# A change to a kernel

A Trainium2 kernel in raw Bass. Each change is traced through the code before it is run; then its result is given, and at the end why.

## The inputs

From the reference program:

~~~python
kernel_name = 'mk_rec_standalone_d1_rec_r8_f56a24'
_drawn_inputs = setup_inputs
def setup_inputs(seed: int=0):
    np.random.seed(seed)
    _w = jnp.asarray
    def _rec_inputs():
        import jax
        import jax.numpy as jnp
        _rk = jax.random.key(seed)
        r_users = jax.random.randint(jax.random.fold_in(_rk, 1), (1024,), 19, 49991, jnp.int32)
        return r_users
    r_users = _rec_inputs()
    def _L0_rec_setup():
        import jax, jax.numpy as jnp
        import numpy as np
        NUM_USERS = 6250
        NUM_ITEMS = 12500
        N_NODES = NUM_USERS + NUM_ITEMS
        NNZ = 250000
        LATENT = 64
        MINI = 16
        N_LAYERS = 3
        BATCH = 1024
        def _propagate(all_emb, rows, cols, vals):
            acc = all_emb
            x = all_emb
            for _ in range(N_LAYERS):
                x = jax.ops.segment_sum(vals[:, None] * x[cols], rows, num_segments=N_NODES)
                acc = acc + x
            return acc / (N_LAYERS + 1)
        def _upsample_nearest(x):
            idx = jnp.arange(LATENT) * MINI // LATENT
            return x[:, idx]
        key = jax.random.key(seed)
        ks = jax.random.split(key, 10)
        return {'emb_user': 0.1 * jax.random.normal(ks[0], (NUM_USERS, LATENT), jnp.float32), 'emb_item': 0.1 * jax.random.normal(ks[1], (NUM_ITEMS, LATENT), jnp.float32), 'bias_user': jnp.zeros((NUM_USERS, 1), jnp.float32), 'bias_item': jnp.zeros((NUM_ITEMS, 1), jnp.float32), 'mm_emb_user': 0.1 * jax.random.normal(ks[2], (NUM_USERS, MINI), jnp.float32), 'mm_emb_item': 0.1 * jax.random.normal(ks[3], (NUM_ITEMS, MINI), jnp.float32), 'graph_vals': jax.random.uniform(ks[4], (NNZ,), jnp.float32) / 32.0, 'users': jax.random.randint(ks[5], (BATCH,), 0, NUM_USERS, jnp.int32), 'graph_rows': jax.random.randint(ks[6], (NNZ,), 0, N_NODES, jnp.int32), 'graph_cols': jax.random.randint(ks[7], (NNZ,), 0, N_NODES, jnp.int32)}
    _L0_rec_all = _L0_rec_setup()
    _L0_rec_in = {k: v for k, v in _L0_rec_all.items() if k in ('emb_user', 'emb_item', 'bias_user', 'bias_item', 'mm_emb_user', 'mm_emb_item', 'graph_vals', 'graph_rows', 'graph_cols')}
    del _L0_rec_all
    return {'r_users': r_users, 'L0_rec_emb_user': _L0_rec_in['emb_user'], 'L0_rec_emb_item': _L0_rec_in['emb_item'], 'L0_rec_bias_user': _L0_rec_in['bias_user'], 'L0_rec_bias_item': _L0_rec_in['bias_item'], 'L0_rec_mm_emb_user': _L0_rec_in['mm_emb_user'], 'L0_rec_mm_emb_item': _L0_rec_in['mm_emb_item'], 'L0_rec_graph_vals': _L0_rec_in['graph_vals'], 'L0_rec_graph_rows': _L0_rec_in['graph_rows'], 'L0_rec_graph_cols': _L0_rec_in['graph_cols']}
def setup_inputs(seed=0):
    import zlib
    import numpy as np
    out = dict(_drawn_inputs(seed))
    spreads = {'L0_rec_bias_user': (0.0, 0.44), 'L0_rec_bias_item': (0.0, 0.1)}
    factors = {'L0_rec_emb_user': 8.0,
     'L0_rec_emb_item': 8.0,
     'L0_rec_mm_emb_user': 8.0,
     'L0_rec_mm_emb_item': 8.0,
     'L0_rec_graph_vals': 8.0}
    for name, (base, spread) in spreads.items():
        noise = np.random.default_rng([zlib.crc32(name.encode()), seed]).standard_normal(out[name].shape)
        drawn = base * np.exp(spread * noise) if base else spread * noise
        out[name] = jnp.asarray(drawn.astype(out[name].dtype))
    for name, factor in factors.items():
        out[name] = (out[name] * factor).astype(out[name].dtype)
    return out
~~~

## The kernel

This version passes the check below. Parts that the changes do not touch are left out, as marked.

~~~python
import itertools
from contextlib import ExitStack
import concourse.bass as bass
from concourse import mybir
FP32 = mybir.dt.float32
BF16 = mybir.dt.bfloat16
I32 = mybir.dt.int32
U16 = mybir.dt.uint16
U8 = mybir.dt.uint8
ALU = mybir.AluOpType
ACT = mybir.ActivationFunctionType
AX = mybir.AxisListType
P = 128
USERS, ITEMS, F, MINI = 6250, 12500, 64, 16
NODES = USERS + ITEMS
NNZ = 250000
BATCH = 1024
LAYERS = 3
TILES = -(-NODES // P)
LOG_N = 18
WIDE = (1 << LOG_N) // P
LOG_WIDE = LOG_N - 7
T = 1960
LAST_E = NNZ - (P - 1) * T
EVEN_P = (P - 1) // 16 * 16
FILL_ROW = 255 * P
LIFT = 24
SENTINEL = -float(1 << 100)
SUPERS = -(-TILES // 2)
BLOCK = 4
CHUNK = P * BLOCK
RUNS = TILES + 2
PAD = BLOCK - 1
PER_SUPER = PAD * (RUNS - 1) + CHUNK - 1
REAL = -(-(NNZ + SUPERS * PER_SUPER) // CHUNK)
DUMMIES = REAL * CHUNK - NNZ
EXTRA = DUMMIES - SUPERS * PER_SUPER
NEVER = 1.0e6
HALF = 64
ROWS_M = 3 * HALF
MWIDE = 16 * ROWS_M
CHUNKS_M = 4 * ROWS_M
SKIP = CHUNKS_M - REAL
CH0 = SKIP // 16 * 16
CHUNKS = CHUNKS_M - CH0
BODIES = CHUNKS // 16
DUOS = CHUNKS // 2
P0 = CH0 // 4
B_FIRST = (2 * HALF * 1024 - DUMMIES) // WIDE
B_EDGE = 2 * HALF * 1024 - DUMMIES - B_FIRST * WIDE
B_LEN = (HALF - B_FIRST) * WIDE
assert CH0 % 4 == 0 and BODIES * 16 == CHUNKS and 0 < B_EDGE < WIDE
PIECE_P = [(P0, HALF, HALF + P0), (HALF, 2 * HALF, 0), (2 * HALF, ROWS_M, 2 * HALF)]
UB = 64
MOST_BLOCKS = (NNZ + SUPERS * (PAD * TILES + PAD)) // BLOCK
UNITS = -(-(MOST_BLOCKS + TILES * UB) // UB)
IU = 8
ITERS = -(-UNITS // IU)
ITERS += ITERS % 2
GOTS = 4
LOADS = [-(-(ITERS - g) // GOTS) for g in range(GOTS)]
UNITS = ITERS * IU
UCOLS = -(-UNITS // P)
POSTS = UNITS * UB
ROW = BLOCK * F + BLOCK // 2
HROW = ROW // 2
assert POSTS % P == 0 and (POSTS // P) % 4 == 0
HG = 14
PAIRS = HG // 2
HIST = T // HG
assert HIST * HG == T and HIST % 2 == 0
VALUES = TILES + 1
PASSES = [(k, [j for j in range(k - 1, -1, -1) if j >= 7] if k > LOG_WIDE else [],
           [j for j in range(k - 1, -1, -1) if j < 7 or k <= LOG_WIDE]) for k in range(1, LOG_N + 1)]
PLACE_ONE = {9: 0, 10: 1, 0: 2, 1: 3, 2: 4, 3: 5, 4: 6, 5: 7, 6: 8, 7: 9, 8: 10}
PLACE_TWO = {16: 0, 17: 1, 11: 2, 12: 3, 13: 4, 14: 5, 15: 6, 9: 7, 10: 8, 7: 9, 8: 10}
STEPS, TURN = [], {}
# ... lines 78 to 83 left out
SORT_STEPS = len(STEPS)
TURNED = [sum(t <= n for t in TURN) for n in range(SORT_STEPS + 1)]
AT = [(n + TURNED[n]) % 2 for n in range(SORT_STEPS + 1)]
OWN_MASK = [t + 1 for t in TURN]
SUBS = [n - sum(m < n for m in OWN_MASK) for n in range(SORT_STEPS + 1)]
WITHIN = {2: 0, 3: 1, 4: 2, 5: 3, 6: 4, 7: 5, 8: 6, 0: 7, 1: 8}
UTILES = -(-USERS // P)
U_LANES = USERS - (UTILES - 1) * P
I_FIRST = UTILES * P - USERS
I_TILES = (NODES // P) - UTILES
I_LAST = NODES - (NODES // P) * P
SIDE = ITEMS // 2
SIDE_TILES = [(USERS + a * SIDE) // P for a in range(2)]
SIDE_LANES = [USERS + a * SIDE - t * P for a, t in enumerate(SIDE_TILES)]
SIDE_TURNS = SIDE_TILES[1] - SIDE_TILES[0] + 1
GROUPS = [(q, min(q + 4, SIDE_TURNS)) for q in range(0, SIDE_TURNS, 4)]
PIECES = [(0, 24), (24, SIDE_TURNS)]
TOT_DONE = 1 + 2 * len(PIECES)
assert SIDE_TILES[1] + SIDE_TURNS == TILES
SPLIT = 21
SPLITS = TILES // SPLIT
assert SPLITS * SPLIT == TILES
PARTS = 3
XT = PARTS * F
NB = 500
MT = BATCH // P
AHEAD = [3, 4, 4]
SLOT = [[0, 1, 2, 0, 1, 2, 0, 1]] + 2 * [[0, 1, 2, 3, 0, 1, 2, 3]]
SINCE = [[next(b for b in range(1, 9) if of[(d - b) % 8] == of[d]) for d in range(8)] for of in SLOT]
RATINGS = [(c, min(NB, SIDE - c)) for c in range(0, SIDE, NB)]
def build(nc, users, emb_u, emb_i, bias_u, bias_i, mm_u, mm_i, vals, rows, cols, out):
    lanes_d = nc.dram_tensor("lanes_d", [1, CHUNKS_M * CHUNK], BF16)
    dummies_d = nc.dram_tensor("dummies_d", [1, B_LEN], I32)
    runs_d = nc.dram_tensor("runs_d", [1, CHUNKS_M * P], BF16)
    posts = nc.dram_tensor("posts", [POSTS + CHUNKS * P, ROW], FP32)
    unit_map = nc.dram_tensor("unit_map", [P, UCOLS], I32)
    user_rows = nc.dram_tensor("user_rows", [P * UTILES, F], FP32)
    out_v = out.rearrange("(p m) (a n) -> p m a n", m=MT, a=2)
    posts_flat = posts.rearrange("r w -> (r w)")
    with ExitStack() as ctx:
        def sb(name, shape, dt):
            return ctx.enter_context(nc.sbuf_tensor(name, shape, dt))
        def sem(name):
            return ctx.enter_context(nc.semaphore(name))
# ... lines 128 to 130 left out
        ring = sb("ring", [P, 10400], FP32)
# ... lines 132 to 134 left out
        xflat = store[:, :].bitcast(BF16)
# ... lines 136 to 154 left out
        def table(a, n, rows_=SUPERS):
            return total[0:rows_, a:a + n]
        W = RUNS + 1
# ... lines 158 to 179 left out
        dflat = dparts[:, :, :, :].rearrange("p s k x -> p (s k x)")
# ... lines 181 to 185 left out
        hot = [of[:, a:a + 1024].bitcast(BF16).rearrange("p (k e) -> p k e", k=2)
               for of, a in ((ring, 2048), (ring, 3072), (new, 0), (new, 1024))]
# ... lines 188 to 193 left out
        rhot = ring[:, 8816:9840].bitcast(BF16).rearrange("p (k e) -> p k e", k=2)
        found = ring[:, 9840:9856].rearrange("p (h e) -> p h e", h=2)
# ... lines 196 to 206 left out
        lows = [ring[:, 5136 + s * 1024:5136 + (s + 1) * 1024].bitcast(BF16).rearrange("p (k e) -> p k e", k=2) for s in range(2)]
        lanes_t = [got[s].rearrange("p u w -> p (u w)").bitcast(BF16).rearrange("p (u w) -> p u w", u=IU)[:, :, 4 * F:2 * HROW] for s in range(GOTS)]
        lanes_c = [ring[:, 9232 + s * 8:9240 + s * 8].bitcast(BF16).rearrange("p (u e) -> p u e", e=2) for s in range(2)]
        spread = [ring[:, (4112, 9248)[s]:(4112, 9248)[s] + 1024].bitcast(BF16).rearrange("p (q l g) -> p q l g", q=2, g=8) for s in range(2)]
        rated = new[:, 0:MT * 2 * NB].rearrange("p (m a n) -> p m a n", m=MT, a=2)
        sides = ring[:, 0:SIDE_TURNS * 2 * F].rearrange("p (q a f) -> p q a f", a=2, f=F)
        user_sums = ring[:, 6400:6400 + UTILES * F]
# ... lines 214 to 220 left out
        iota_l = sb("iota_l", [P, P], FP32)
# ... lines 222 to 225 left out
        earlier = sb("earlier", [P, SUPERS], FP32)
        ones_f = sb("ones_f", [P, P], FP32)
        zeros = sb("zeros", [P, RUNS], FP32)
        nothing = sb("nothing", [P, 512], BF16)
        wide_lane = sb("wide_lane", [P, P, 8], BF16)
        turn_i = sb("turn_i", [P, 8], I32)
        gray_i = sb("gray_i", [P, 1], I32)
        place_i = sb("place_i", [P, 2], I32)
# ... lines 234 to 243 left out
        psum = ctx.enter_context(nc.psum_tensor("psum", [P, 8, 512], FP32))
        joint = psum[0:SUPERS, 0, 0:TILES]
        above = psum[0:SUPERS, 1, 0:1]
        ahead_p = psum[0:SUPERS, 2, 0:TILES]
        per_tile = psum[:, 3, 0:TILES]
        dturn = [psum[:, 4, 0:SUPERS], psum[0:RUNS - P, 5, 0:SUPERS]]
        masks = [psum[:, 2 * b:2 * b + 2, :].rearrange("p a c -> p (a c)").bitcast(I32) for b in range(2)]
        mmasks = [psum[:, 3 * b:3 * b + 3, :].rearrange("p a c -> p (a c)").bitcast(I32) for b in range(2)]
        s_const = sem("s_const")
        s_blank = sem("s_blank")
# ... lines 254 to 303 left out
        s_found = sem("s_found")
        s_looked = sem("s_looked")
# ... lines 306 to 312 left out
        s_sent = sem("s_sent")
        s_msg = sem("s_msg")
        s_added = sem("s_added")
        s_scat = [sem(f"s_scat{h}") for h in range(2)]
        s_got = [sem(f"s_got{s}") for s in range(GOTS)]
        s_spread = sem("s_spread")
# ... lines 319 to 343 left out
        def of_side(a, g):
            first, last = GROUPS[g]
            lo = max(first * P, SIDE_LANES[a])
            hi = min(last * P, SIDE_LANES[a] + SIDE)
            return lo - first * P, hi - first * P, lo - SIDE_LANES[a], hi - SIDE_LANES[a]
        def copy_side(engine_copy, a, g):
            lo, hi, to, end = of_side(a, g)
            rows_a = slice(a * F, (a + 1) * F)
            return engine_copy(items_t[rows_a, to:end], psum[rows_a, g % 4, lo:hi])
        def pair(of, bit, way):
            at = (PLACE_ONE if way == 1 else PLACE_TWO)[bit]
            v = of[:, 0:WIDE].rearrange("p (a w c) -> p a w c", w=2, c=1 << at)
            return [v[:, :, 0, :]], [v[:, :, 1, :]]
        def bank_of(of, b):
            return of[:, b * 512:(b + 1) * 512].rearrange("p (i q) -> p i q", q=4)
        def bank_turned(b, way):
            if way == "out":
                return psum[:, 4 + b, :].rearrange("p (i q) -> p i q", q=4)
            return psum[:, 4 + b, :].rearrange("p (q i) -> p i q", q=4)
        def bank_natural(bank):
            return bank.rearrange("p (q m z) -> p q z m", q=4, z=4)
        def merged(of, bit, way):
            if way == 2 and bit == 10:
                cuts = ((0, WIDE, WIDE // 2), (WIDE, MWIDE, HALF))
            elif way == 2:
                cuts = ((0, MWIDE, 512 if bit == 9 else 1 << (bit - LOG_WIDE)),)
            else:
                cuts = ((0, MWIDE, 1 << WITHIN[bit]),)
            views = [of[:, a:b].rearrange("p (a w c) -> p a w c", w=2, c=c) for a, b, c in cuts]
            return [v[:, :, 0, :] for v in views], [v[:, :, 1, :] for v in views]
        def group(of, g):
            if g == 2:
                return [of[:, WIDE:MWIDE].rearrange("p (k o s) -> p o k s", o=2, s=HALF)]
            return [of[:, 0:WIDE].rearrange("p (o k s) -> p o k s", o=2, s=P)[:, :, :, g * HALF:(g + 1) * HALF]]
        def by_row(of, p):
            if p == 2 * HALF:
                return of[:, WIDE:MWIDE].rearrange("p (k o s) -> p s o k", o=2, s=HALF)
            s, n = (HALF + P0, HALF - P0) if p == P0 else (0, HALF)
            return of[:, 0:WIDE].rearrange("p (o k s) -> p s o k", o=2, s=P)[:, s:s + n, :, :]
        MSTEPS_HIGH = [16, 15, 14, 13, 12, 11, 10, 9]
        MSTEPS_LOW = [8, 7, 6, 5, 4, 3, 2, 1, 0]
        TURNS = 2 * (LOG_N - LOG_WIDE)
        KEY_SORTED = SORT_STEPS + 4 * TURNS
        KEY_M1 = KEY_SORTED + 6
        KEY_HIGH = KEY_M1 + 2 + len(MSTEPS_HIGH)
        KEY_M2 = KEY_HIGH + 6
        KEY_LOW = KEY_M2 + len(MSTEPS_LOW)
        KEY_M3 = KEY_LOW + 6
        LOAD_HIGH = SORT_STEPS + 2 + len(MSTEPS_HIGH)
        LOAD_LOW = LOAD_HIGH + len(MSTEPS_LOW)
# ... lines 394 to 399 left out
        AT_SORTED = AT[SORT_STEPS]
        MASKS_SORTED = SUBS[SORT_STEPS]
        AT_M1 = 1 - AT_SORTED
        AT_HIGH = (AT_M1 + 1 + len(MSTEPS_HIGH)) % 2
        AT_M2 = 1 - AT_HIGH
        AT_LOW = (AT_M2 + len(MSTEPS_LOW)) % 2
        AT_M3 = 1 - AT_LOW
        AHEADS = SORT_STEPS + 1 + len(MSTEPS_HIGH) + len(MSTEPS_LOW)
        block = ctx.enter_context(nc.Block())
        @block.sync
        def _(sp):
# ... lines 411 to 428 left out
            for a, b in ((0, per // 4), (per // 4, per // 2), (per // 2, 3 * per // 4), (3 * per // 4, per)):
                sp.dma_start(posts_v[:, a:b, :], blank.rearrange("p (o w) -> p o w", o=1).broadcast_to([P, b - a, 4 * ROW])).then_inc(s_zeroed, 16)
            sp.wait_ge(s_uword, 1)
            sp.dma_start(unit_map[:, :], unit_word[:, :]).then_inc(s_umap, 16)
# ... lines 433 to 458 left out
                def runs(i, h):
                    sp.wait_ge(s_rhot, i * 4 + (2 * h + 2))
                    sp.sem_inc(s_sppace, 1)
                    sp.dma_start(runs_r[h], runs_d[0:1, bass.ds(i * (16 * P) + (CH0 + h * 8) * P, 8 * P)].broadcast_to([P, 8 * P])).then_inc(s_drow[h], 16)
                def lanes(i, final):
                    for h in range(2):
                        if layer == 0 and not (final and h == 1):
                            runs(i + h, 1 - h)
                        for b in range(2):
                            sp.wait_ge(s_hots, i * 8 + (layer * DUOS + h * 4 + b * 2 + 2))
                            sp.sem_inc(s_sppace, 1)
                            sp.dma_start(idx[b], lanes_d[0:1, bass.ds(i * (16 * CHUNK) + (CH0 + h * 8 + b * 4) * CHUNK, 4 * CHUNK)].broadcast_to([P, 4 * CHUNK])).then_inc(s_idx[b], 16)
# ... lines 471 to 480 left out
                def load(i, g):
                    t = i * GOTS + (layer * ITERS + g)
                    sp.wait_ge(s_digits, t + 1)
                    sp.sem_inc(s_sppace, 1)
                    sp.dma_start(got[g], posts_flat[bass.ds(i * (GOTS * IU * UB * ROW) + g * IU * UB * ROW, IU * UB * ROW)].rearrange(
                        "(u p w) -> p u w", u=IU, w=HROW)).then_inc(s_got[g], 16)
# ... lines 487 to 504 left out
        def _(act):
# ... lines 506 to 510 left out
            def ahead(n):
                if n:
                    act.wait_ge(s_load, n)
                else:
                    act.wait_ge(s_vals, 48)
                    act.wait_ge(s_blank, 4)
                if TURNED[n]:
                    act.wait_ge(s_lturn, 4 * TURNED[n])
                nc.scalar.activation(loads[1 - AT[n]][:, 0:WIDE], loads[AT[n]][:, 0:WIDE], ACT.Copy).then_inc(s_ahead, 1)
            def mask_of(n):
                act.wait_ge(s_greater, SUBS[n] + 1)
                if n >= 2:
                    act.wait_ge(s_load, n - 1)
                nc.scalar.activation(masks[n % 2].bitcast(FP32), greater[SUBS[n] % 2], ACT.Relu).then_inc(s_mask, 1)
            def bring_keys(n):
                for b in range(2):
                    act.wait_ge(s_turned, 8 * (TURNED[n] - 1) + b + 1)
                    nc.scalar.activation(bank_of(keys[AT[n]], b), bank_turned(b, TURN[n]), ACT.Copy).then_inc(s_key, 1)
            def bring_loads(n):
                act.wait_ge(s_load, n)
                for b in range(4):
                    act.wait_ge(s_turned, 8 * (TURNED[n] - 1) + 4 + b + 1)
                    nc.scalar.activation(bank_of(loads[AT[n]], b), bank_turned(b, TURN[n]), ACT.Copy).then_inc(s_lturn, 1)
# ... lines 534 to 547 left out
            def ahead_m(n, at):
                act.wait_ge(s_load, n)
                nc.scalar.activation(loads[1 - at], loads[at], ACT.Copy).then_inc(s_ahead, 1)
# ... lines 551 to 569 left out
            def cast_one(layer, q):
                a, b = q * SPLIT, (q + 1) * SPLIT
                nc.scalar.activation(xparts[:, a:b, 0, :], new3[:, a:b, :], ACT.Copy).then_inc(s_x1, 1)
            def cast_two(layer, q):
                a, b = q * SPLIT, (q + 1) * SPLIT
                act.wait_ge(s_xr, layer * SPLITS + q + 1)
                nc.scalar.activation(xparts[:, a:b, 1, :], rest[q % 2], ACT.Copy).then_inc(s_x2, 1)
            for layer in range(LAYERS):
# ... lines 578 to 585 left out
                with act.Fori(0, BODIES) as i:
                    for n in range(16):
# ... lines 588 to 590 left out
                        if n % 2 == 0:
                            act.wait_ge(s_added, i * 8 + (layer * DUOS + n // 2 + 5))
                        for b in range(BLOCK):
                            of = msg[:, n, b // 2 * HROW + b % 2 * F:b // 2 * HROW + b % 2 * F + F]
# ... lines 595 to 598 left out
                def convert(i, g):
                    s, t = g % 2, i * GOTS + (layer * ITERS + g)
                    act.wait_ge(s_got[g], i * 16 + (layer * LOADS[g] + 1) * 16)
                    act.wait_ge(s_unit, t + 1)
                    nc.scalar.activation(lanes_c[s], lanes_t[g], ACT.Copy).then_inc(s_laned, 1)
                    nc.scalar.activation(high[s], got_high[g], ACT.Copy).then_inc(s_copied, 1)
                    for k, scale in enumerate((2.0 ** -15, 2.0 ** -23)):
                        last = nc.scalar.activation(digits[s][:, k, :].rearrange("p (u w) -> p u w", u=IU), got_byte[g][k],
                                                    ACT.Copy, scale=scale)
                    last.then_inc(s_digits, 1)
# ... lines 609 to 613 left out
            for g in range(len(GROUPS)):
                act.wait_ge(s_turns, g + 1)
                copy_side(lambda to, of: nc.scalar.activation(to, of, ACT.Copy), 0, g).then_inc(s_side[0], 1)
            act.wait_ge(s_uemb, 16 * MT)
            nc.scalar.activation(ustage, who_emb.rearrange("p m (o f) -> p m o f", o=1).broadcast_to([P, MT, 2, F]),
# ... lines 619 to 626 left out
        def _(pool):
# ... lines 628 to 637 left out
            def greater_of(n):
                k, j, way = STEPS[n]
                low, high = pair(keys[AT[n]], j, way)
                if n:
                    pool.wait_ge(s_key, n + 4 * TURNED[n])
                if j == k - 1 and k <= LOG_WIDE:
                    pool.wait_ge(s_flipped, k)
                if SUBS[n] >= 2:
                    pool.wait_ge(s_mask, SUBS[n] - 1)
                nc.gpsimd.tensor_tensor(greater[SUBS[n] % 2].rearrange("p (a c) -> p a c", c=low[0].shape[2]), low[0], high[0],
                                        ALU.subtract).then_inc(s_greater, 1)
# ... lines 649 to 668 left out
            for m in range(MT):
                pool.indirect_dma_start(
                    out=who_bias[:, m:m + 1], out_offset=None, in_=bias_u[:, :],
                    in_offset=bass.IndirectOffsetOnAxis(ap=who_i[:, 0, m:m + 1], axis=0)).then_inc(s_whobias, 16)
            pool.wait_ge(s_urows, 16)
            for m in range(MT):
                pool.indirect_dma_start(
                    out=who_emb[:, m, :], out_offset=None, in_=user_rows[:, :],
                    in_offset=bass.IndirectOffsetOnAxis(ap=who_i[:, 3, m:m + 1], axis=0)).then_inc(s_uemb, 16)
        @block.vector
        def _(dve):
            chain = [0]
            def link(ins):
                chain[0] += 1
                ins.then_inc(s_dve, 1)
                dve.wait_ge(s_dve, chain[0])
# ... lines 685 to 704 left out
            link(nc.vector.tensor_scalar(gray_i[:, :], place_i[:, 0:1], 1, None, ALU.logical_shift_right))
            nc.vector.tensor_scalar(ident[:, :], iota_l[:, :], lane_f[:, 0:1], None, ALU.is_equal)
            nc.vector.tensor_scalar(earlier[:, :], iota_l[:, 0:SUPERS], lane_f[:, 0:1], None, ALU.is_gt).then_inc(s_ready, 1)
            nc.vector.tensor_copy(wide_lane[:, :, :], iota_l[:, :].rearrange("p (l o) -> p l o", o=1).broadcast_to([P, P, 8]))
            nc.vector.tensor_scalar(lane_f[:, 1:2], lane_f[:, 0:1], float(P), None, ALU.add)
            nc.vector.tensor_scalar(late[:, :], lane_f[:, 0:1], float(SUPERS - 1), NEVER, ALU.is_equal, ALU.mult)
            nc.vector.tensor_scalar(edges[:, 0:1], lane_f[:, 0:1], 256.0, 256.0 + RUNS - 1, ALU.mult, ALU.add)
# ... lines 712 to 728 left out
            link(nc.vector.tensor_copy(col_b, bits_b))
            def hot_group(i, s, first):
                if not first:
                    dve.wait_ge(s_hotused, i * 2 + (s - 1))
                of = [b[:, bass.ds(i * (2 * HG) + s * HG, HG)].rearrange("p (g o c) -> p g o c", o=1, c=2) for b in (col_b, row_b)]
                split = SUPERS * HG
                for x, a, n in ((0, 0, SUPERS), (1, split, VALUES)):
                    last = nc.vector.tensor_tensor(hots[s][:, a:a + n * HG].rearrange("p (g v c) -> p g v c", g=PAIRS, c=2),
                                                   of[x].broadcast_to([P, PAIRS, n, 2]),
                                                   value_no[:, 0:n, :].rearrange("p (o v) c -> p o v c", o=1).broadcast_to([P, PAIRS, n, 2]),
                                                   ALU.is_equal)
                last.then_inc(s_hot, 1)
# ... lines 741 to 761 left out
            small = mini.rearrange("p t (f o) -> p (t f) o", o=1)
            nc.vector.tensor_tensor(new4, new4, small.broadcast_to([P, TILES * MINI, F // MINI]), ALU.add).then_inc(s_x0, 1)
            dve.wait_ge(s_hotused, HIST)
            link(nc.vector.memset(incl, 0.0))
# ... lines 766 to 839 left out
            def flips(k, n):
# ... lines 841 to 855 left out
                last.then_inc(s_flipped, 1)
            def compare(n, keyed, low, high, low_to, high_to, mask, inplace=False):
                if n:
                    dve.wait_ge(s_key, keyed)
# ... lines 860 to 871 left out
            def short_runs(v):
                if len(v.shape) > 3 or v.shape[2] < 512:
                    return v
                if v.shape[1] > 1:
                    return v.rearrange("p a (x c) -> p x a c", c=256)
                return v.rearrange("p a (y x c) -> p x (a y) c", y=2, c=256)
            def follow(aheads, low_v, high_v, low_vto, high_vto, mask):
                dve.wait_ge(s_ahead, aheads)
                for v, to, m in zip(high_v, low_vto, mask):
                    nc.vector.copy_predicated(short_runs(to), short_runs(m), short_runs(v))
                for v, to, m in zip(low_v, high_vto, mask):
                    last = nc.vector.copy_predicated(short_runs(to), short_runs(m), short_runs(v))
                last.then_inc(s_load, 1)
            def mask_at(n):
                return masks[n % 2].rearrange("p (a c) -> p a c", c=pair(keys[0], *STEPS[n][1:])[0][0].shape[2])
# ... lines 887 to 899 left out
            def move_values(n):
# ... lines 901 to 915 left out
                else:
                    m = m.rearrange("p a (o c) -> p a o c", o=1).broadcast_to([P, WIDE // 2 // c, 2, c])
                nc.vector.copy_predicated(to, m, of).then_inc(s_load, 1)
            def bring(n):
                dve.wait_ge(s_greater, SUBS[n])
# ... lines 921 to 951 left out
            for b in range(6):
                dve.wait_ge(s_turned, TN_M1 + b + 1)
                of, to = psum[:, 6 + b % 2, :], keys[AT_M1][:, b * 512:(b + 1) * 512]
                if b < 4:
                    of, to = bank_natural(of), to.rearrange("p (q z m) -> p q z m", q=4, z=4)
                nc.vector.tensor_scalar(to, of, -1.0 / (1 << LIFT) if b < 4 else 1.0, None, ALU.mult).then_inc(s_key, 1)
            a, b = AT_M1, 1 - AT_M1
            n = SORT_STEPS
# ... lines 960 to 971 left out
            def merge(n, j, way, keyed, at):
                low, high = merged(keys[at], j, way)
                at_m = itertools.accumulate([0] + [v.shape[1] * v.shape[2] for v in low])
                mask = [mmasks[n % 2][:, a:a + v.shape[1] * v.shape[2]].rearrange("p (a c) -> p a c", c=v.shape[2])
                        for a, v in zip(at_m, low)]
                compare(n, keyed, low, high, *merged(keys[1 - at], j, way), mask)
                dve.wait_ge(s_mask, n - SORT_STEPS + MASKS_SORTED + 1)
                follow(n, *merged(loads[at], j, way), *merged(loads[1 - at], j, way), mask)
# ... lines 980 to 1031 left out
            nc.vector.tensor_tensor(slot_off[:, :].rearrange("o (i u) -> o i u", u=IU), offs,
                                    offs[:, :, 0:1].broadcast_to([1, P * UCOLS // IU, IU]), ALU.subtract).then_inc(s_slots, 1)
            dve.wait_ge(s_slots, 1)
            def keep_rest(layer, q):
                a, b = q * SPLIT, (q + 1) * SPLIT
                dve.wait_ge(s_x1, layer * SPLITS + q + 1)
                if q >= 2:
                    dve.wait_ge(s_x3, layer * SPLITS + q - 1)
                nc.vector.tensor_tensor(rest[q % 2], new3[:, a:b, :], xparts[:, a:b, 0, :], ALU.subtract).then_inc(s_xr, 1)
            def take(layer, q):
                a, b = q * SPLIT, (q + 1) * SPLIT
                if layer == 0:
                    nc.vector.tensor_copy(total3[:, a:b, :], new3[:, a:b, :]).then_inc(s_taken, 1)
                else:
                    nc.vector.tensor_tensor(total3[:, a:b, :], total3[:, a:b, :], new3[:, a:b, :], ALU.add).then_inc(s_taken, 1)
            def third_part(layer, q):
                a, b = q * SPLIT, (q + 1) * SPLIT
                dve.wait_ge(s_x2, layer * SPLITS + q + 1)
                dve.wait_ge(s_xr, layer * SPLITS + q + 1)
                nc.vector.tensor_tensor(xparts[:, a:b, 2, :], rest[q % 2], xparts[:, a:b, 1, :], ALU.subtract).then_inc(s_x3, 1)
            for layer in range(LAYERS):
# ... lines 1053 to 1059 left out
                dve.wait_ge(s_x3, (layer + 1) * SPLITS)
                def join(sent, d):
                    dve.wait_ge(s_sent, sent)
                    sums = psum[:, SLOT[layer][d] * 2:SLOT[layer][d] * 2 + 2, :].rearrange("p s (a e x f) -> p (s a) e f x", a=2, e=2, x=2)
                    nc.vector.tensor_reduce(msg_sums[:, d, :, :].rearrange("p a (e f) -> p a e f", f=F), sums, AX.X, ALU.add).then_inc(s_added, 1)
                def run_hots(i, h, part, first=False):
                    if part == 0:
                        dve.wait_ge(s_drow[h], i * 16 + 16)
                    if not first:
                        dve.wait_ge(s_looked, i * 4 + (2 * h + part - 1))
                    at = slice(part * 4 * P, (part + 1) * 4 * P)
                    for k in range(2):
                        last = nc.vector.tensor_scalar(rhot[:, k, at], runs_r[h][:, at], lane_f[:, k:k + 1], None, ALU.is_equal)
                    last.then_inc(s_rhot, 1)
                def place(i, h):
                    dve.wait_ge(s_looked, i * 4 + (2 * h + 2))
                    nc.vector.tensor_reduce(found[:, h, :], psum[:, 6 + h, 0:8 * PARTS].rearrange("p (c x) -> p c x", x=PARTS),
                                            AX.X, ALU.add).then_inc(s_found, 1)
                    dve.wait_ge(s_found, i * 2 + (h + 3))
                    nc.vector.tensor_tensor(dest_m[:, bass.ds(i * 16 + h * 8, 8)], found[:, h, :], dest_m[:, bass.ds(i * 16 + h * 8, 8)],
                                            ALU.add).then_inc(s_placing, 1)
                def refill(i, h, first):
                    dve.wait_ge(s_msg, i * 16 + (done + h * 8 + 8))
                    if layer == 0:
                        dve.wait_ge(s_placing, i * 2 + (h + 1))
                    if layer or not first:
                        dve.wait_ge(s_scat[h], i * 128 + layer * BODIES * 128)
                    if layer == 0:
                        dve.sem_inc(s_dvepace, 1)
                    at = bass.ds(i * 16 + h * 8, 8)
                    nc.vector.tensor_copy(dring[:, h, :], dest_m[:, at])
                    nc.vector.tensor_copy(msg_lanes[:, h * 8:h * 8 + 8, :, :], lanes_m[:, at, :].rearrange("p s (a e) -> p s a e", e=2))
                    nc.vector.tensor_copy(vring[:, h, :].rearrange("p (s e) -> p s e", e=BLOCK), vals_m[:, at, :]).then_inc(s_ringed, 1)
                def send(i, first, final=False):
                    for h in range(2):
                        for j in range(4):
                            d = h * 4 + j
                            dve.wait_ge(s_sent, i * 8 + (layer * DUOS + d + 1))
                            if not (first and d < AHEAD[layer]):
                                join(i * 8 + (layer * DUOS + d + 5 - AHEAD[layer]), (d - AHEAD[layer]) % 8)
                            if j % 2 == 0:
                                dve.wait_ge(s_idx[j // 2], i * 32 + (layer * BODIES * 2 + h + 1) * 16)
                            if first and d == 2:
                                dve.wait_ge(s_taken, layer * SPLITS + 2)
                            for k in range(2):
                                last = nc.vector.tensor_scalar(hot[d % 4][:, k, :], idx[j // 2][:, j % 2 * 2 * CHUNK:(j % 2 + 1) * 2 * CHUNK],
                                                               lane_f[:, k:k + 1], None, ALU.is_equal)
                            last.then_inc(s_hots, 1)
                            if j == AHEAD[layer] - 1:
                                if layer == 0:
                                    place(i, h)
                                refill(i, h, first)
                            if first and d < SPLITS:
                                take(layer, d)
                            if layer == 0 and j % 2 == 0 and not (final and h == 1):
                                run_hots(i + h, 1 - h, j // 2)
                if layer == 0:
                    for part in range(2):
# ... lines 1118 to 1123 left out
                    send(0, True)
                    with dve.Fori(1, BODIES) as i:
                        send(i, False)
                for d in range(8 - AHEAD[layer], 8):
                    join((layer + 1) * DUOS - 8 + d + 5, d)
                def prepare(i, s):
                    it = layer * ITERS + s
                    dve.wait_ge(s_laned, i * 2 + (it + 1))
                    dve.wait_ge(s_copied, i * 2 + (it + 1))
                    nc.vector.tensor_scalar(power[s].bitcast(U16), high[s].rearrange("p u w -> p (u w)").bitcast(U16), 0xFF80, None,
                                            ALU.bitwise_and).then_inc(s_power, 1)
                    for q in range(2):
                        nc.vector.tensor_tensor(spread[s][:, q, :, :].rearrange("p l (u e) -> p l u e", e=2),
                                                lanes_c[s][:, 4 * q:4 * q + 4, :].rearrange("p (o u) e -> p o u e", o=1).broadcast_to([P, P, 4, 2]),
                                                wide_lane[:, :, :].rearrange("p l (u e) -> p l u e", e=2), ALU.is_equal).then_inc(s_spread, 1)
                    dve.wait_ge(s_power, i * 2 + (it + 1))
                    dve.wait_ge(s_digits, i * 2 + (it + GOTS + 1))
                    nc.vector.tensor_tensor(lows[s], digits[s], power[s].rearrange("p (o e) -> p o e", o=1).broadcast_to([P, 2, IU * 2 * F]),
                                            ALU.mult).then_inc(s_lows, 1)
                def add(i, s, at_t):
                    it = layer * ITERS + s
                    dve.wait_ge(s_unit, i * 2 + (it + 3))
                    dve.wait_ge(s_add, i * 2 + (it + 2))
                    tiles = new[:, bass.ds(at_t, IU * F)]
                    nc.vector.tensor_tensor(tiles, tiles, psum[:, s % 2, :], ALU.add).then_inc(s_add, 1)
                def tiles_at(first, n):
                    return nc.values_load_multi_w_load_instructions(
                        first_off[0:1, bass.ds(first, n)], engines=(mybir.EngineType.DVE,), min_val=0,
                        max_val=(TILES - 1) * F, skip_runtime_bounds_check_because="the chip clamps each to (TILES - 1) * F above")[1]
# ... lines 1153 to 1187 left out
        def _(pe):
# ... lines 1189 to 1191 left out
            pe.matmul(psum[:, 6, :], ones_f[:, :], diagonals[:, 0:4 * P], start=True, stop=True)
            pe.matmul(psum[:, 7, 0:3 * P], ones_f[:, :], diagonals[:, 4 * P:7 * P], start=True, stop=True).then_inc(s_signs, 1)
            split = SUPERS * HG
            with pe.Fori(0, HIST // 2) as i:
# ... lines 1196 to 1203 left out
            pe.wait_ge(s_sums, 1)
            pe.matmul(above, earlier[0:SUPERS, :], incl[:, TILES - 1:TILES], start=True, stop=True).then_inc(s_above, 1)
            pe.wait_ge(s_blocks, 1)
            pe.matmul(ahead_p, earlier[0:SUPERS, :], blocks[:, 0:TILES], start=True, stop=True)
            pe.matmul(per_tile, ones_f[0:SUPERS, :], blocks[:, 0:TILES], start=True, stop=True).then_inc(s_perrow, 1)
            pe.wait_ge(s_delta, 1)
            pe.transpose(dturn[0], delta[:, 0:P], ident[0:SUPERS, 0:SUPERS])
# ... lines 1211 to 1213 left out
                def columns_of(side, b, q):
                    if TURN[n] == "out":
                        return side[:, b * 512:(b + 1) * 512].rearrange("p (i q) -> p q i", q=4)[:, q, :]
                    return side[:, (4 * b + q) * P:(4 * b + q + 1) * P]
# ... lines 1218 to 1232 left out
            def room(b, key_from, keyed, load_from):
                if b >= 2:
                    if b - 2 < keyed:
                        pe.wait_ge(s_key, key_from + b - 1)
                    else:
                        pe.wait_ge(s_lturn, load_from + b - 2 - keyed + 1)
            def flat_turn(of, b, q):
                n = 4 * b + q
                return of[:, n * P:(n + 1) * P]
            def sorted_turn(of, b, q):
                return of[:, 0:WIDE].rearrange("p (l r) -> p r l", r=16)[:, b + 4 * q, :]
# ... lines 1244 to 1277 left out
            for layer in range(LAYERS):
# ... lines 1279 to 1284 left out
                def supers(i, n):
                    return nc.values_load_multi_w_load_instructions(
                        super_d[0:1, bass.ds(i * 16 + n, 4)], engines=(mybir.EngineType.PE,), min_val=0,
                        max_val=(SUPERS - 1) * 2 * PARTS, skip_runtime_bounds_check_because="the chip clamps each above")[1]
                def look_up(i, h, part, at_d):
                    for m in range(2):
                        for k in range(2):
                            c = part * 2 + m
                            last = pe.matmul(psum[:, 6 + h, c * PARTS:(c + 1) * PARTS], rhot[:, k, c * P:(c + 1) * P],
                                             dflat[:, bass.ds(at_d[part % 2 * 2 + m] + k * PARTS, PARTS)], start=(k == 0), stop=(k == 1))
                    if part % 2 == 1:
                        last.then_inc(s_looked, 1)
                def look_half(i, h, half):
                    pe.wait_ge(s_rhot, i * 4 + (2 * h + half + 5))
                    if half == 0:
                        pe.wait_ge(s_found, i * 2 + (h + 1))
                    return supers(i, h * 8 + half * 4)
                def sums(i, final):
                    for n in range(16):
                        d, c = n // 2, n % 4
                        if c == 0:
                            at_d = supers(i, n)
                        if n % 2 == 0:
                            pe.wait_ge(s_hots, i * 8 + (layer * DUOS + d + 5))
                            pe.wait_ge(s_added, i * 8 + (layer * DUOS + d + 5 - SINCE[layer][d]))
                        bank = SLOT[layer][d] * 2 + n % 2
                        for b in range(BLOCK):
                            for k in range(2):
                                of = hot[d % 4][:, k, n % 2 * CHUNK + b * P:n % 2 * CHUNK + (b + 1) * P]
                                pe.matmul(psum[:, bank, b * 2 * F:(b + 1) * 2 * F], of, xflat[:, bass.ds(at_d[c] * F + k * XT, 2 * F)],
                                          start=(k == 0), stop=False, skip_group_check=True)
                                last = pe.matmul(psum[:, bank, (2 * b + 1) * F:(2 * b + 2) * F], of, xflat[:, bass.ds(at_d[c] * F + (k * XT + 2 * F), F)],
                                                 start=False, stop=(k == 1), skip_group_check=True)
                        if n % 2 == 1:
                            last.then_inc(s_sent, 1)
                        if layer == 0 and n % 2 == 1 and not (final and n >= 8):
# ... lines 1321 to 1326 left out
                else:
# ... lines 1328 to 1333 left out
                    sums(BODIES - 1, True)
                pe.wait_ge(s_added, (layer + 1) * DUOS + 4)
                pe.matmul(psum[:, 0, 0:F], nothing[:, 0:P], nothing[:, 0:F], start=True, stop=True, skip_group_check=True).then_inc(s_marked, 1)
                with pe.Fori(0, ITERS // 2) as i:
                    for s in range(2):
# ... lines 1339 to 1344 left out
                        for u in range(IU):
                            if u % 4 == 0:
                                pe.wait_ge(s_spread, i * 4 + (it * 2 + u // 4 + 1))
                            for e in range(2):
                                pe.matmul(psum[:, s, bass.ds(at_u[u], F)], spread[s][:, u // 4, :, u % 4 * 2 + e],
                                                 high[s][:, u, e * F:(e + 1) * F], start=False, stop=True, skip_group_check=True)
                        pe.wait_ge(s_lows, i * 2 + (it + 1))
                        for u in range(IU):
                            for e in range(2):
                                for k in range(2):
                                    last = pe.matmul(psum[:, s, bass.ds(at_u[u], F)], spread[s][:, u // 4, :, u % 4 * 2 + e],
                                                     lows[s][:, k, (2 * u + e) * F:(2 * u + e + 1) * F], start=False, stop=True, skip_group_check=True)
                        last.then_inc(s_unit, 1)
            for g, (first, end) in enumerate(GROUPS):
                pe.wait_ge(s_tot, 3 if end <= PIECES[0][1] else TOT_DONE)
                if g >= 4:
                    for a in range(2):
# ... lines 1362 to 1384 left out
_INS = ["r_users", "L0_rec_emb_user", "L0_rec_emb_item", "L0_rec_bias_user", "L0_rec_bias_item",
        "L0_rec_mm_emb_user", "L0_rec_mm_emb_item", "L0_rec_graph_vals", "L0_rec_graph_rows",
        "L0_rec_graph_cols"]
def kernel(**inputs):
# ... lines 1389 to 1394 left out
    for name in _INS:
# ... lines 1396 to 1399 left out
        args.append(nc.dram_tensor(name, a.shape, _mybir.dt.from_np(a.dtype), kind="ExternalInput").ap())
    args.append(nc.dram_tensor("out", (BATCH, ITEMS), _mybir.dt.float32, kind="ExternalOutput").ap())
# ... lines 1402 to 1405 left out
~~~

## The check

Each version is built for the chip and then run in the instruction-level simulator with its race detector on. The run must end, and the outputs must be finite and agree with the reference within bounds. A version can fail by a data race, a semaphore race, a deadlock, NaN or inf, wrong values, a read of memory that it has not written, or a refusal by the build. The simulator fills memory that was never written with NaN and refuses most reads of bytes that still belong to an earlier tile. The race detector takes semaphore waits and drains, with what follows from them, as order. Queue order serves between TensorE's matmuls and transposes, except in the row-tile case below; on another engine it does not order a compute instruction's write after an earlier compute instruction's read, whatever the distance. It also counts as data races, when nothing orders them, two engines on one PSUM bank and 32-partition quadrant, reads included; two matmuls from different row tiles of one tiling mode into one bank and quadrant; and two Pool instructions in which different Q7 cores both read or both write the same 16 partitions, the cores being counted from each operand's start partition. A wait on an engine's compute instruction covers its earlier compute instructions. Most reads of SBUF or PSUM bytes last written under another tensor's name are refused, padding included.

## Change 1, to the kernel above

~~~diff
--- before.py
+++ after.py
@@ -107,9 +107,7 @@
 XT = PARTS * F
 NB = 500
 MT = BATCH // P
-AHEAD = [3, 4, 4]
-SLOT = [[0, 1, 2, 0, 1, 2, 0, 1]] + 2 * [[0, 1, 2, 3, 0, 1, 2, 3]]
-SINCE = [[next(b for b in range(1, 9) if of[(d - b) % 8] == of[d]) for d in range(8)] for of in SLOT]
+AHEAD = 4
 RATINGS = [(c, min(NB, SIDE - c)) for c in range(0, SIDE, NB)]
 def build(nc, users, emb_u, emb_i, bias_u, bias_i, mm_u, mm_i, vals, rows, cols, out):
     lanes_d = nc.dram_tensor("lanes_d", [1, CHUNKS_M * CHUNK], BF16)
@@ -207,7 +205,7 @@
         lows = [ring[:, 5136 + s * 1024:5136 + (s + 1) * 1024].bitcast(BF16).rearrange("p (k e) -> p k e", k=2) for s in range(2)]
         lanes_t = [got[s].rearrange("p u w -> p (u w)").bitcast(BF16).rearrange("p (u w) -> p u w", u=IU)[:, :, 4 * F:2 * HROW] for s in range(GOTS)]
         lanes_c = [ring[:, 9232 + s * 8:9240 + s * 8].bitcast(BF16).rearrange("p (u e) -> p u e", e=2) for s in range(2)]
-        spread = [ring[:, (4112, 9248)[s]:(4112, 9248)[s] + 1024].bitcast(BF16).rearrange("p (q l g) -> p q l g", q=2, g=8) for s in range(2)]
+        spread = [ring[:, (4112, 9248)[s]:(4112, 9248)[s] + 1024].bitcast(BF16).rearrange("p (u l e) -> p u l e", u=IU, e=2) for s in range(2)]
         rated = new[:, 0:MT * 2 * NB].rearrange("p (m a n) -> p m a n", m=MT, a=2)
         sides = ring[:, 0:SIDE_TURNS * 2 * F].rearrange("p (q a f) -> p q a f", a=2, f=F)
         user_sums = ring[:, 6400:6400 + UTILES * F]
@@ -227,7 +225,7 @@
         ones_f = sb("ones_f", [P, P], FP32)
         zeros = sb("zeros", [P, RUNS], FP32)
         nothing = sb("nothing", [P, 512], BF16)
-        wide_lane = sb("wide_lane", [P, P, 8], BF16)
+        wide_lane = sb("wide_lane", [P, P, 2], BF16)
         turn_i = sb("turn_i", [P, 8], I32)
         gray_i = sb("gray_i", [P, 1], I32)
         place_i = sb("place_i", [P, 2], I32)
@@ -247,6 +245,7 @@
         ahead_p = psum[0:SUPERS, 2, 0:TILES]
         per_tile = psum[:, 3, 0:TILES]
         dturn = [psum[:, 4, 0:SUPERS], psum[0:RUNS - P, 5, 0:SUPERS]]
+        found_p = [psum[:, 4 * h + 3, 2 * XT:2 * XT + 8 * PARTS] for h in range(2)]
         masks = [psum[:, 2 * b:2 * b + 2, :].rearrange("p a c -> p (a c)").bitcast(I32) for b in range(2)]
         mmasks = [psum[:, 3 * b:3 * b + 3, :].rearrange("p a c -> p (a c)").bitcast(I32) for b in range(2)]
         s_const = sem("s_const")
@@ -705,7 +704,7 @@
             link(nc.vector.tensor_scalar(gray_i[:, :], place_i[:, 0:1], 1, None, ALU.logical_shift_right))
             nc.vector.tensor_scalar(ident[:, :], iota_l[:, :], lane_f[:, 0:1], None, ALU.is_equal)
             nc.vector.tensor_scalar(earlier[:, :], iota_l[:, 0:SUPERS], lane_f[:, 0:1], None, ALU.is_gt).then_inc(s_ready, 1)
-            nc.vector.tensor_copy(wide_lane[:, :, :], iota_l[:, :].rearrange("p (l o) -> p l o", o=1).broadcast_to([P, P, 8]))
+            nc.vector.tensor_copy(wide_lane[:, :, :], iota_l[:, :].rearrange("p (l o) -> p l o", o=1).broadcast_to([P, P, 2]))
             nc.vector.tensor_scalar(lane_f[:, 1:2], lane_f[:, 0:1], float(P), None, ALU.add)
             nc.vector.tensor_scalar(late[:, :], lane_f[:, 0:1], float(SUPERS - 1), NEVER, ALU.is_equal, ALU.mult)
             nc.vector.tensor_scalar(edges[:, 0:1], lane_f[:, 0:1], 256.0, 256.0 + RUNS - 1, ALU.mult, ALU.add)
@@ -1060,7 +1059,7 @@
                 dve.wait_ge(s_x3, (layer + 1) * SPLITS)
                 def join(sent, d):
                     dve.wait_ge(s_sent, sent)
-                    sums = psum[:, SLOT[layer][d] * 2:SLOT[layer][d] * 2 + 2, :].rearrange("p s (a e x f) -> p (s a) e f x", a=2, e=2, x=2)
+                    sums = psum[:, d % 2 * 4:d % 2 * 4 + 4, 0:2 * XT].rearrange("p a (e x f) -> p a e f x", e=2, x=PARTS)
                     nc.vector.tensor_reduce(msg_sums[:, d, :, :].rearrange("p a (e f) -> p a e f", f=F), sums, AX.X, ALU.add).then_inc(s_added, 1)
                 def run_hots(i, h, part, first=False):
                     if part == 0:
@@ -1073,7 +1072,7 @@
                     last.then_inc(s_rhot, 1)
                 def place(i, h):
                     dve.wait_ge(s_looked, i * 4 + (2 * h + 2))
-                    nc.vector.tensor_reduce(found[:, h, :], psum[:, 6 + h, 0:8 * PARTS].rearrange("p (c x) -> p c x", x=PARTS),
+                    nc.vector.tensor_reduce(found[:, h, :], found_p[h].rearrange("p (c x) -> p c x", x=PARTS),
                                             AX.X, ALU.add).then_inc(s_found, 1)
                     dve.wait_ge(s_found, i * 2 + (h + 3))
                     nc.vector.tensor_tensor(dest_m[:, bass.ds(i * 16 + h * 8, 8)], found[:, h, :], dest_m[:, bass.ds(i * 16 + h * 8, 8)],
@@ -1095,8 +1094,8 @@
                         for j in range(4):
                             d = h * 4 + j
                             dve.wait_ge(s_sent, i * 8 + (layer * DUOS + d + 1))
-                            if not (first and d < AHEAD[layer]):
-                                join(i * 8 + (layer * DUOS + d + 5 - AHEAD[layer]), (d - AHEAD[layer]) % 8)
+                            if not (first and d < AHEAD):
+                                join(i * 8 + (layer * DUOS + d + 1), (d - AHEAD) % 8)
                             if j % 2 == 0:
                                 dve.wait_ge(s_idx[j // 2], i * 32 + (layer * BODIES * 2 + h + 1) * 16)
                             if first and d == 2:
@@ -1105,13 +1104,13 @@
                                 last = nc.vector.tensor_scalar(hot[d % 4][:, k, :], idx[j // 2][:, j % 2 * 2 * CHUNK:(j % 2 + 1) * 2 * CHUNK],
                                                                lane_f[:, k:k + 1], None, ALU.is_equal)
                             last.then_inc(s_hots, 1)
-                            if j == AHEAD[layer] - 1:
+                            if j == AHEAD - 1:
                                 if layer == 0:
                                     place(i, h)
                                 refill(i, h, first)
                             if first and d < SPLITS:
                                 take(layer, d)
-                            if layer == 0 and j % 2 == 0 and not (final and h == 1):
+                            if layer == 0 and j % 2 == 1 and not (final and h == 1):
                                 run_hots(i + h, 1 - h, j // 2)
                 if layer == 0:
                     for part in range(2):
@@ -1124,7 +1123,7 @@
                     send(0, True)
                     with dve.Fori(1, BODIES) as i:
                         send(i, False)
-                for d in range(8 - AHEAD[layer], 8):
+                for d in range(8 - AHEAD, 8):
                     join((layer + 1) * DUOS - 8 + d + 5, d)
                 def prepare(i, s):
                     it = layer * ITERS + s
@@ -1133,9 +1132,10 @@
                     nc.vector.tensor_scalar(power[s].bitcast(U16), high[s].rearrange("p u w -> p (u w)").bitcast(U16), 0xFF80, None,
                                             ALU.bitwise_and).then_inc(s_power, 1)
                     for q in range(2):
-                        nc.vector.tensor_tensor(spread[s][:, q, :, :].rearrange("p l (u e) -> p l u e", e=2),
-                                                lanes_c[s][:, 4 * q:4 * q + 4, :].rearrange("p (o u) e -> p o u e", o=1).broadcast_to([P, P, 4, 2]),
-                                                wide_lane[:, :, :].rearrange("p l (u e) -> p l u e", e=2), ALU.is_equal).then_inc(s_spread, 1)
+                        nc.vector.tensor_tensor(spread[s][:, 4 * q:4 * q + 4, :, :],
+                                                lanes_c[s][:, 4 * q:4 * q + 4, :].rearrange("p u (o e) -> p u o e", o=1).broadcast_to([P, 4, P, 2]),
+                                                wide_lane[:, :, :].rearrange("p (o l) e -> p o l e", o=1).broadcast_to([P, 4, P, 2]),
+                                                ALU.is_equal).then_inc(s_spread, 1)
                     dve.wait_ge(s_power, i * 2 + (it + 1))
                     dve.wait_ge(s_digits, i * 2 + (it + GOTS + 1))
                     nc.vector.tensor_tensor(lows[s], digits[s], power[s].rearrange("p (o e) -> p o e", o=1).broadcast_to([P, 2, IU * 2 * F]),
@@ -1290,8 +1290,9 @@
                     for m in range(2):
                         for k in range(2):
                             c = part * 2 + m
-                            last = pe.matmul(psum[:, 6 + h, c * PARTS:(c + 1) * PARTS], rhot[:, k, c * P:(c + 1) * P],
-                                             dflat[:, bass.ds(at_d[part % 2 * 2 + m] + k * PARTS, PARTS)], start=(k == 0), stop=(k == 1))
+                            last = pe.matmul(found_p[h][:, c * PARTS:(c + 1) * PARTS], rhot[:, k, c * P:(c + 1) * P],
+                                             dflat[:, bass.ds(at_d[part % 2 * 2 + m] + k * PARTS, PARTS)], start=(k == 0), stop=(k == 1),
+                                             skip_group_check=True)
                     if part % 2 == 1:
                         last.then_inc(s_looked, 1)
                 def look_half(i, h, half):
@@ -1306,15 +1307,12 @@
                             at_d = supers(i, n)
                         if n % 2 == 0:
                             pe.wait_ge(s_hots, i * 8 + (layer * DUOS + d + 5))
-                            pe.wait_ge(s_added, i * 8 + (layer * DUOS + d + 5 - SINCE[layer][d]))
-                        bank = SLOT[layer][d] * 2 + n % 2
+                            pe.wait_ge(s_added, i * 8 + (layer * DUOS + d + 3))
                         for b in range(BLOCK):
+                            to = psum[:, d % 2 * 4 + n % 2 * 2 + b // 2, b % 2 * XT:(b % 2 + 1) * XT]
                             for k in range(2):
-                                of = hot[d % 4][:, k, n % 2 * CHUNK + b * P:n % 2 * CHUNK + (b + 1) * P]
-                                pe.matmul(psum[:, bank, b * 2 * F:(b + 1) * 2 * F], of, xflat[:, bass.ds(at_d[c] * F + k * XT, 2 * F)],
-                                          start=(k == 0), stop=False, skip_group_check=True)
-                                last = pe.matmul(psum[:, bank, (2 * b + 1) * F:(2 * b + 2) * F], of, xflat[:, bass.ds(at_d[c] * F + (k * XT + 2 * F), F)],
-                                                 start=False, stop=(k == 1), skip_group_check=True)
+                                last = pe.matmul(to, hot[d % 4][:, k, n % 2 * CHUNK + b * P:n % 2 * CHUNK + (b + 1) * P],
+                                                 xflat[:, bass.ds(at_d[c] * F + k * XT, XT)], start=(k == 0), stop=(k == 1), skip_group_check=True)
                         if n % 2 == 1:
                             last.then_inc(s_sent, 1)
                         if layer == 0 and n % 2 == 1 and not (final and n >= 8):
@@ -1346,13 +1344,13 @@
                             if u % 4 == 0:
                                 pe.wait_ge(s_spread, i * 4 + (it * 2 + u // 4 + 1))
                             for e in range(2):
-                                pe.matmul(psum[:, s, bass.ds(at_u[u], F)], spread[s][:, u // 4, :, u % 4 * 2 + e],
+                                pe.matmul(psum[:, s, bass.ds(at_u[u], F)], spread[s][:, u, :, e],
                                                  high[s][:, u, e * F:(e + 1) * F], start=False, stop=True, skip_group_check=True)
                         pe.wait_ge(s_lows, i * 2 + (it + 1))
                         for u in range(IU):
                             for e in range(2):
                                 for k in range(2):
-                                    last = pe.matmul(psum[:, s, bass.ds(at_u[u], F)], spread[s][:, u // 4, :, u % 4 * 2 + e],
+                                    last = pe.matmul(psum[:, s, bass.ds(at_u[u], F)], spread[s][:, u, :, e],
                                                      lows[s][:, k, (2 * u + e) * F:(2 * u + e + 1) * F], start=False, stop=True, skip_group_check=True)
                         last.then_inc(s_unit, 1)
             for g, (first, end) in enumerate(GROUPS):
~~~

### Trace

1. The hunks, in order.
 - `AHEAD` becomes the scalar 4; `SLOT` and `SINCE` go.
 - `spread` is viewed as `p u l e` instead of `p q l g`, over the same 1024 words.
 - `wide_lane` shrinks from [P,P,8] to [P,P,2].
 - `found_p[h]` is new: bank 4h+3, columns 384 to 407.
 - The `wide_lane` copy broadcasts 2 instead of 8.
 - `join` reads banks `d % 2 * 4` to +3, columns 0 to 383, and reduces x=3.
 - `place` reduces `found_p[h]` instead of bank 6+h.
 - `send` uses `AHEAD` 4 in every layer, and `run_hots` moves to odd j.
 - The tail joins start at d=4.
 - `prepare` builds `spread` in the new layout.
 - `look_up` writes `found_p[h]`.
 - `sums` writes one 192-column product per (b,k) into bank `d%2*4 + n%2*2 + b//2`, and waits `s_added` at D+3.
 - The unit matmuls read `spread[s][:, u, :, e]`.

2. `spread` and `wide_lane`. 8·128·2 = 2048 bf16 is 1024 words, the same region. Each q writes `[:, 4q:4q+4, :, :]`, and both broadcast inputs have shape [P,4,P,2]. The reader takes units 0 to 3 after the first `s_spread` increment and 4 to 7 after the second, matching `it * 2 + u // 4 + 1`. `wide_lane[:, l, e]` holds l for both e, and its copy covers the whole smaller tensor. This part agrees.

3. The arithmetic of `sums`. A chunk has four blocks of 192 columns, two per bank: columns 0 to 383. Each group is k=0 with `start` followed at once by k=1. The Trainium skill's PSUM page says a starting matmul clears the bits, not the data, of the whole bank on its quadrants. Is an open group cut? b=1 starts only after b=0 has its k=1, and a look-up starts after a duo is finished. No group is open across another's start. `xflat` columns from `at_d*F + k*XT`, 192 long, cover the 128+64 of before. The three parts x lie side by side as `join`'s `(e x f)`, and the reduce over x gives 4·2·64 elements for `msg_sums[:, d]`. Values hold.

4. The semaphore bases. The tail `join((layer+1)*DUOS - 8 + d + 5, d)` shows that duo D is sent when `s_sent` reaches D+5, so the count begins at 4. PE's final wait `(layer + 1) * DUOS + 4` shows the same base for `s_added`: duo D is joined at D+5. PE's `s_hots` wait at D+5 fits base 4 too. At trip D, the vector engine waits `s_sent` D+1 (duo D-4 sent), joins D-4 and makes the hots of D. PE at D needs hots D and `s_added` D+3, so join D-2, which is issued in vector trip D+2.

5. Does that deadlock? Trips 0 to 3 have no join. PE takes D=0 (`s_added` ≥ 3) and D=1 (≥ 4) at once. Trip 4 joins 0 and releases PE's D=2; trip 5 joins 1 and releases D=3. In the middle, trip D+2 needs only duo D-2 sent, so PE at D is released. The look-ups of (i,1) need `run_hots` from trips 8i+1 and 8i+3; those wait `s_looked` at 4i+1 and 4i+2, covering look-ups of (i,0), earlier work. `place(i,1)` in trip 8i+7 needs look-ups of (i,1), whose hots were made four trips before. No printed wait closes a cycle.

6. Reuse of the sums banks between duos. Duos of one parity share four banks. D waits for join D-2, and joins are in vector order, so the earlier contents have been read. `join` of D-1 uses the other four banks while PE writes D. Between sums and joins alone, the two-set scheme is ordered.

7. The new tenants: `found_p[0]` lies in bank 3, inside the even set (banks 0 to 3), and `found_p[1]` in bank 7, inside the odd set. Earlier, layer 0 kept sums in slots 0 to 2, banks 0 to 5, with look-ups alone in 6 and 7. Question: what orders `place(i, 0)`, reading bank 3, against the sums of even duos?
 - `place(i, 0)` runs in vector trip 8i+3, as `j == AHEAD - 1`. Its waits so far are `s_sent` ≥ 8i+4 (duo 8i-1 sent) and `s_looked` ≥ 4i+2 (look-ups of (i,0)).
 - For i=0 that is `s_sent` ≥ 4, the starting value, and look-ups that must precede the first `sums`, since the ones in `sums` make later halves (the exact lines 1321 to 1326 are left out).
 - PE's duo 0 needs `s_hots` ≥ 5 (trip 0) and `s_added` ≥ 3 (below the starting value). Neither waits for trip 3.
 - Duo 0 at n=1, b=2,3 writes `psum[:, 3, 0:192]` and `psum[:, 3, 192:384]`. `place(0, 0)` reads `psum[:, 3, 384:408]`.
 Neither side waits for the other: PE first waits past trip 3 at D=2 (`s_added` ≥ 5, from trip 4).

8. The same in a middle body, i=5. PE at D=40 needs join 38, issued in trip 42. `place(5, 0)` is in trip 43, having required duo 39 sent and `s_looked` ≥ 22. Duo 40's writes to bank 3 therefore lie between trip 42's join and `s_sent` 45, and trip 43 waits only for 44. Unordered again. Disjoint columns do not help: the PSUM page says a different address in one bank and quadrant still collides, and these operands span all 128 partitions.

9. Could `s_found` close it? `look_half` waits `s_found` only before a look-up into the same `found_p[h]`; the sums of duo 8i have no such wait. The second wait in `place`, `s_found` at i*2+h+3, is the vector engine on itself. `s_msg` in `refill` comes after `place`. Nothing printed closes the gap.

10. The mirror case: `place(i, 1)` in trip 8i+7 reads bank 7. It has duo 8i+3 sent and look-ups of (i,1), while duo 8i+5 is held to trip 8i+7's join, and duo 8i+4 writes only banks 0 to 3. Duo 8i+5 is released by that join, which precedes `place` in the same trip, and writes bank 7 with no wait on `place`. Unordered as well. Duo 8i+1 stands likewise to bank 7, but not to `place(i, 0)`.

11. Look-ups against joins: a look-up into bank 7 following an even duo would also meet `join` of the odd duo before it, for PE has waited only for D-2. Its exact placement is in left-out lines, so the finding does not lean on it.

12. Forecast: shapes, values and progress hold. Bank 3 is written by PE in duo 8i and read by the vector engine in `place(i, 0)` with no order, already in body 0 of layer 0. The expected first failure is a data race of the PSUM-bank kind.

Verdict before the run: it fails with a data race (chance of passing: 9 in 100).

### Result

The version failed with a data race.

~~~text
PsumBankConflict: PSUM bank conflict (core 0): DVE READ(psum) and the earlier PE WRITE(psum) both use PSUM bank 3, partitions 0-31, and nothing orders them: the earlier instruction is PE instruction #2584 and engine DVE is only synchronized with PE instructions through #2568.
Prior Instruction I-7870 :  PE Matmult out=[dt.float32@psum_set+1728:[[4096, 128], [1, 192]]] in=[dt.bfloat16@store_set:R[PE_tmp_7862][[28416, 128], [1, 192]], dt.bfloat16@ring_set+6016:[[20800, 128], [1, 128]]] start_tensor_calc=False stop_tensor_calc=True tile_size=(128, 128) tile_position=(0, 0)  update:S[s_sent]++1
Current Instruction I-5458 : DVE TensorReduce wait:S[s_looked]>=2 out=[dt.float32@ring_set+9840:[[10400, 128], [1, 8]]] in=[dt.float32@psum_set+1920:[[4096, 128], [3, 8], [1, 3]]] op=AluOpType.add axis=AxisListType.X  update:S[s_found]++1
~~~

## Trying a fix

Steps 7 and 8 found it: offset 1728 is bank 3 column 192, written by `sums`; 1920 is column 384, read by `place(0, 0)` after `s_looked` 2. Steps 10 and 11 add `place(i, 1)` and look-ups against joins, so layer 0 needs look-up banks free of sums.

~~~diff
--- before.py
+++ after.py
@@ -246,5 +246,5 @@
         per_tile = psum[:, 3, 0:TILES]
         dturn = [psum[:, 4, 0:SUPERS], psum[0:RUNS - P, 5, 0:SUPERS]]
-        found_p = [psum[:, 4 * h + 3, 2 * XT:2 * XT + 8 * PARTS] for h in range(2)]
+        found_p = [psum[:, 6 + h, 0:8 * PARTS] for h in range(2)]
         masks = [psum[:, 2 * b:2 * b + 2, :].rearrange("p a c -> p (a c)").bitcast(I32) for b in range(2)]
         mmasks = [psum[:, 3 * b:3 * b + 3, :].rearrange("p a c -> p (a c)").bitcast(I32) for b in range(2)]
@@ -1060,5 +1060,6 @@
                 def join(sent, d):
                     dve.wait_ge(s_sent, sent)
-                    sums = psum[:, d % 2 * 4:d % 2 * 4 + 4, 0:2 * XT].rearrange("p a (e x f) -> p a e f x", e=2, x=PARTS)
+                    base = d % 2 * 4 if layer else 0
+                    sums = psum[:, base:base + 4, 0:2 * XT].rearrange("p a (e x f) -> p a e f x", e=2, x=PARTS)
                     nc.vector.tensor_reduce(msg_sums[:, d, :, :].rearrange("p a (e f) -> p a e f", f=F), sums, AX.X, ALU.add).then_inc(s_added, 1)
                 def run_hots(i, h, part, first=False):
@@ -1308,7 +1309,7 @@
                         if n % 2 == 0:
                             pe.wait_ge(s_hots, i * 8 + (layer * DUOS + d + 5))
-                            pe.wait_ge(s_added, i * 8 + (layer * DUOS + d + 3))
+                            pe.wait_ge(s_added, i * 8 + (layer * DUOS + d + (3 if layer else 4)))
                         for b in range(BLOCK):
-                            to = psum[:, d % 2 * 4 + n % 2 * 2 + b // 2, b % 2 * XT:(b % 2 + 1) * XT]
+                            to = psum[:, (d % 2 * 4 if layer else 0) + n % 2 * 2 + b // 2, b % 2 * XT:(b % 2 + 1) * XT]
                             for k in range(2):
                                 last = pe.matmul(to, hot[d % 4][:, k, n % 2 * CHUNK + b * P:n % 2 * CHUNK + (b + 1) * P],
~~~

Layer 0 keeps sums in banks 0 to 3 and look-ups in 6 and 7. Duo D then waits `s_added` D+4, join D-1, issued in vector trip D+3 before anything that needs duo D, so progress holds. Layers 1 and 2 keep both sets; the end wait `DUOS + 4` covers the last `place`. Products stay 192 wide. The risk is a left-out wait, or a second fault in the new `spread` layout or in the moved `run_hots`. Chance of passing: 83 in 100.

The patched version passed the check.

The run confirms that separate banks remove the conflict; the patched version was not run on a chip. It cures the fault. Given up in layer 0 are the spare-column placement and the second set, so duo D's sums can no longer overlap join D-1. "layer 0 needs look-up banks free of sums" is too strong: waits ordering the shared banks would also do. No run tested a hunk alone.

## Why change 1 failed

The deciding rule, in the check and the Trainium skill's PSUM page, is bank × quadrant: disjoint columns do not help. Before the change, layer 0's `SLOT` values 0 to 2 confined sums to banks 0 to 5, and `psum[:, 6 + h, ...]` belonged to look-ups alone, ordered by `s_looked` and `s_found`.

A run on a chip would be harmed when the accesses overlap: the PSUM page measures a TensorE write with a VectorE read raising `PSUM_COLLISION` and wrong reads, disjoint columns included.

The trace in hindsight. Step 7 decided it, predicting bank 3, duo 0 and `place(0, 0)`.

Step 10 closes with "Duo 8i+1 stands likewise to bank 7", which is false if it claims a missing order: `place(i, 1)` in trip 8i+7 follows `s_sent` ≥ 8i+8, while duo 8i+1 is sent at 8i+6; after the preceding `place(i-1, 1)`, duo 8i+1 awaits join 8i-1 from trip 8i+3. The rest of step 10, duo 8i+5 against `place(i, 1)` on bank 7, recounts correctly from the printed waits, though the look-up lines between the duos are left out; no run reported it, and the patched version lacks it.

Step 11 rested on left-out lines and stays open for the failing version; in layer 0 of the patched version joins and look-ups share no bank. The failing result does not test step 5's deadlock argument. The patched version ran to its end with a higher `s_added` threshold in layer 0 and the same waits otherwise. The failing version's lower threshold asks for less, so that run supports step 5's conclusion.

To carry over. When a change places a small PSUM result in spare columns of a bank that another stream of matmuls fills, check that the result's reader is ordered with every matmul into that bank on the quadrants it reads, since the hazard goes by bank and quadrant and not by column.
